# A change to a kernel

A Trainium2 kernel in raw Bass. Each change is traced through the code before it is run; then its result is given, and at the end why.

## The inputs

From the reference program:

~~~python
kernel_name = 'mk_decoder_preln_d1_seqx_r4_0e5453'
~~~

The reference program's inputs, by name, type and shape:

~~~text
x: float32 [8, 512, 256]
ctx_1024: float32 [8, 512, 256]
L0_attn_W_A: float32 [16, 256]
L0_attn_W_V: float32 [256, 256]
L0_attn_W_O: float32 [256, 256]
L0_attn_b_O: float32 [256]
L0_xattn_WK: float32 [256, 256]
L0_xattn_WV: float32 [256, 256]
L0_xattn_WQ: float32 [256, 256]
L0_ffn_router_w: float32 [256, 16]
L0_ffn_wg_r: float32 [16, 256, 64]
L0_ffn_wu_r: float32 [16, 256, 64]
L0_ffn_wd_r: float32 [16, 64, 256]
L0_ffn_wg_s: float32 [2, 256, 128]
L0_ffn_wu_s: float32 [2, 256, 128]
L0_ffn_wd_s: float32 [2, 128, 256]
~~~

## The kernel

This version passes the check below. Parts that the changes do not touch are left out, as marked.

~~~python
from contextlib import ExitStack
import concourse.bass as bass
from concourse import mybir
P = 128
ALU = mybir.AluOpType
ACT = mybir.ActivationFunctionType
AX = mybir.AxisListType
F32 = mybir.dt.float32
F16 = mybir.dt.float16
BF16 = mybir.dt.bfloat16
U32 = mybir.dt.uint32
I32 = mybir.dt.int32
B, S, E = 8, 512, 256
H, D = 16, 16
NE, MR = 16, 64
C = S // P
K2 = E // P
NSH = 2
PAIRS = NE * MR // P
MID = NSH + PAIRS
PAD = P
ZROW = PAD + S
EPS = 1e-5
NEG = -1e30
SLOTS = 3
X_H = 256.0
X_W = 64.0
X_Z = 4096.0
X_V = 16.0
X_MIX = 64.0
X_QK = 1024.0
# ... lines 32 to 41 stand in the diff
class Signal:
    def __init__(self, sem, per_round, before=0):
        self.sem, self.per_round, self.before = sem, per_round, before
    def at(self, n, count):
        return n * self.per_round + (count + self.before)
class Banks:
    def __init__(self, order, banks, ready, taken):
# ... lines 49 to 52 left out
        self.ready, self.taken = Signal(ready, n, n), Signal(taken, n, n)
    def bank(self, use):
        return self.banks[self.order.index(use) % 2]
    def is_ready(self, it, use):
        return self.ready.at(it, self.order.index(use) + 1)
    def was_ready(self, it, use):
        return self.ready.at(it, self.order.index(use) + 1 - len(self.order))
    def is_taken(self, it, use):
        return self.taken.at(it, self.order.index(use) + 1)
    def is_free(self, it, use):
        return self.taken.at(it, self.order.index(use) - 1)
    def reach(self, eng, signal, it, use=None):
        key = (id(eng), signal is self.ready)
        at = self.reached.get(key, 0)
        to = len(self.order) if use is None else self.order.index(use)
        if to > at:
            eng.wait_ge(signal.sem, signal.at(it, at))
            eng.sem_inc(signal.sem, to - at)
        self.reached[key] = 0 if use is None else to + 1
    def fill(self, pe, it, use):
        self.reach(pe, self.ready, it, use)
        pe.wait_ge(self.taken.sem, self.is_free(it, use))
    def take(self, dve, it, use):
        self.reach(dve, self.taken, it, use)
    def begin(self, eng, signal, use):
        eng.sem_inc(signal.sem, self.order.index(use))
        self.reached[(id(eng), signal is self.ready)] = self.order.index(use)
# ... lines 80 to 83 left out
def decoder_layer(nc, x, ctxT, wa, wv, wo, bo, wq, wk, wvx, rw, gu_s, wd_s, gu_r, wd_r, out):
    with ExitStack() as ctx:
        def sb(name, shape, dt=F32):
            return ctx.enter_context(nc.sbuf_tensor(name, shape, dt))
        def bank(name, shape=(P, 512), dt=F32):
            return ctx.enter_context(nc.psum_tensor(name, list(shape), dt))
        def sem(name):
            return ctx.enter_context(nc.semaphore(name))
        def sig(name, per_batch, before=0):
            return Signal(sem(name), per_batch, before)
        w_a = sb("w_a", [P, 2, K2, H], F16)
        w_v = sb("w_v", [P, 2, K2, E], F16)
        w_o = sb("w_o", [P, 2, K2, E], F16)
        w_q = sb("w_q", [P, 2, K2, E], F16)
        w_k = sb("w_k", [P, 2, K2, E], F16)
        w_qk = sb("w_qk", [P, 2, K2, E], F16)
        w_vx = sb("w_vx", [P, 2, K2, E], F16)
        w_r = sb("w_r", [P, 2, K2, NE], F16)
        w_gu = sb("w_gu", [P, 2, K2, 2 * MID * P], F16)
        w_d = sb("w_d", [P, 2, MID, E], F16)
        NS, NR = 2 * NSH * P, 2 * PAIRS * P
        ident = sb("ident", [P, P])
        ident16 = sb("ident16", [P, P], BF16)
# ... lines 107 to 113 stand in the diff
        x_in = sb("x_in", [P, C, E])
        x_bo = sb("x_bo", [P, C, E])
        h1 = sb("h1", [P, C, E])
        h1T = sb("h1T", [P, 2, K2, S], F16)
        z_nmax = sb("z_nmax", [H, 1])
        z_bias = sb("z_bias", [H, 1])
        z_exp = sb("z_exp", [H, S])
        z_sum = sb("z_sum", [H, 1])
        z_rsum = sb("z_rsum", [H, 1])
        z_norm = sb("z_norm", [H, S])
        z_parts = sb("z_parts", [H, 2, S], F16)
        toep = sb("toep", [P, 2, H, S], F16)
        val = sb("val", [P, 2, C, E], F16)
        cT_in = sb("cT_in", [P, K2, S])
        cT = sb("cT", [P, 2, K2, S], F16)
        mix = sb("mix", [P, C, E])
        mixT = sb("mixT", [P, 2, K2, S], F16)
        vx = sb("vx", [P, 2, C, E], F16)
        qT = sb("qT", [P, 2, K2, S], F16)
        x_res = sb("x_res", [P, C, E])
        h2 = sb("h2", [P, C, E])
        h2T = sb("h2T", [P, 2, K2, S], F16)
# ... lines 136 to 140 left out
        prob = sb("prob", [P, 2, S])
        probT = sb("probT", [P, 2, 2, S], F16)
        h3 = sb("h3", [P, C, E])
        x_out = sb("x_out", [P, C, E])
        h3T = sb("h3T", [P, 2, K2, S], F16)
        logit = sb("logit", [P, C, NE])
# ... lines 147 to 149 left out
        l_shift = sb("l_shift", [P, C, NE])
        l_exp = sb("l_exp", [P, C, NE])
        e2_in = sb("e2_in", [P, C])
        e2 = sb("e2", [P, C])
# ... lines 154 to 166 stand in the diff
        mean_var = [sb(f"mean_var{n}", [P, C, 2]) for n in range(3)]
        var_eps = [sb(f"var_eps{n}", [P, C]) for n in range(3)]
        rstd = [sb(f"rstd{n}", [P, C]) for n in range(3)]
        loads = [
# ... lines 171 to 176 left out
            ("rw", rw, w_r, K2, NE),
            ("gu_s", gu_s, w_gu[:, :, :, 0:NS], K2, NS),
            ("wd_s", wd_s, w_d[:, :, 0:NSH], NSH, E),
            ("gu_r", gu_r, w_gu[:, :, :, NS:NS + NR], K2, NR),
            ("wd_r", wd_r, w_d[:, :, NSH:MID], PAIRS, E),
        ]
        names = [n for n, *_ in loads]
        EARLY, MIDDLE = names.index("wk") + 1, names.index("rw")
        borrowed = {"gu_s": (x_out, 0), "wd_s": (h3, 0), "wo": (h3, 2), "wvx": (x_res, 0)}
        stage = sb("stage", [P, sum(k * n for name, _, _, k, n in loads if name not in borrowed)])
        staged, at = {}, 0
        for name, _, _, k, n in loads:
            if name in borrowed:
                buffer, c = borrowed[name]
                flat = buffer[:, c:c + k * n // E].rearrange("p c e -> p (c e)")
            else:
# ... lines 193 to 202 stand in the diff
        w_lo = sem("w_lo")
        qk_product = sem("qk_product")
        qk_hi = sem("qk_hi")
        qk_lo = sem("qk_lo")
        const_made = sem("const_made")
# ... lines 208 to 243 left out
        x_kept = sig("x_kept", 1, 1)
        logit_copied = sig("logit_copied", 1)
        topped = sig("topped", 1)
# ... lines 247 to 257 stand in the diff
        y_taken = sig("y_taken", 1, 2)
        def hold(eng, signal, value):
            eng.wait_ge(signal.sem, value)
            eng.sem_inc(held[eng.engine], 1)
        def backwards(row):
            return row.rearrange("p (c t) -> p c t", t=P)[:, :, ::-1]
# ... lines 264 to 272 stand in the diff
            iteration(B, False, True, True, False)
            iteration(B + 1, False, False, True, False)
        block = ctx.enter_context(nc.Block())
        @block.sync
        def _(sp):
            def load_x(b):
                sp.wait_ge(h_ready[0].sem, h_ready[0].at(b, 0))
                sp.wait_ge(x_biased.sem, x_biased.at(b, 0))
                sp.dma_start(x_in[:], x[b].rearrange("(c p) e -> p c e", p=P)).then_inc(x_loaded.sem, 16)
            def load_context(b):
                sp.wait_ge(c_split.sem, c_split.at(b, 0))
                sp.dma_start(cT_in[:], ctxT[b].rearrange("(k p) s -> p k s", p=P)).then_inc(c_loaded.sem, 16)
            load_x(0)
            for n, (name, src, _, _, _) in enumerate(loads):
                sp.dma_start(staged[name], src.rearrange("(k p) n -> p k n", p=P)).then_inc(w_loaded[n], 16)
                if name == "wk":
                    sp.dma_start(b_o[:], bo.partition_broadcast(P)).then_inc(bo_loaded, 16)
                    load_context(0)
            sp.wait_ge(const_made, 1)
            for b in range(B):
                sp.dma_start(z_dram[b, :, 0:PAD], zeros16[:]).then_inc(pads_stored, 16)
            sp.wait_ge(pads_stored, 16 * B)
            def iteration(it, f, m, d, n):
                if f:
                    sp.wait_ge(z_split.sem, z_split.at(it, 1))
                    sp.dma_start(z_dram[it, :, PAD:ZROW].rearrange("(a h) s -> h a s", a=2),
# ... lines 299 to 304 stand in the diff
                        sp.wait_ge(mix_ready.sem, mix_ready.at(it - 1, 2))
                    for a in range(2):
                        src = z_dram[it, a * H:(a + 1) * H, PAD - P + 1:ZROW]
                        skewed = bass.AP(src.tensor, src.offset, [[1, P], [ZROW, H], [1, S]])
                        sp.dma_start(toep[:, a], skewed).then_inc(toep_loaded.sem, 16)
                if n:
                    if m:
                        load_x(it + 1)
                    load_context(it + 1)
# ... lines 314 to 339 stand in the diff
            pool.sem_inc(x_kept.sem, 1)
            pool.sem_inc(mid_split.sem, MID)
            pool.wait_ge(bo_loaded, 16)
            def reciprocal_deviation(b, n):
                hold(pool, aggr_done[n], aggr_done[n].at(b, 1))
                pool.tensor_scalar(var_eps[n][:], mean_var[n][:, :, 1], EPS, X_H ** -2, ALU.add,
                                   ALU.mult).then_inc(eps_added[n].sem, 1)
                pool.wait_ge(eps_added[n].sem, eps_added[n].at(b, 1))
                pool.tensor_tensor(rstd[n][:], var_eps[n][:], minus_half[:], ALU.pow).then_inc(rstd_done[n].sem, 1)
            def part_mid(b, j):
                pool.wait_ge(mid_hi.sem, mid_hi.at(b, j + 1))
                pool.tensor_tensor(mid[:, 1, j % SLOTS], gated[:, j % SLOTS], mid[:, 0, j % SLOTS],
                                   ALU.subtract).then_inc(mid_split.sem, 1)
# ... lines 353 to 356 left out
            def part_context_columns(b, k):
                pool.wait_ge(c_hi.sem, c_hi.at(b, k + 1))
                pool.tensor_tensor(cT[:, 1, k], cT_in[:, k], cT[:, 0, k], ALU.subtract).then_inc(c_split.sem, 1)
            def iteration(it, f, m, d, n):
                if f and not m:
                    add_bias(it)
                if f:
                    if it is not 0:
                        pool.wait_ge(z_stored.sem, z_stored.at(it, 0))
                    hold(pool, score.taken, score.is_taken(it, "z"))
                    pool.tensor_scalar(z_norm[:], z_exp[:], z_rsum[:], X_Z, ALU.mult, ALU.mult)\
                        .then_inc(z_scaled.sem, 1)
                    hold(pool, z_scaled, z_scaled.at(it, 1))
                    pool.tensor_copy(z_parts[:, 0], z_norm[:]).then_inc(z_scaled.sem, 1)
                    pool.wait_ge(z_scaled.sem, z_scaled.at(it, 2))
                    pool.tensor_tensor(z_parts[:, 1], z_norm[:], z_parts[:, 0], ALU.subtract).then_inc(z_split.sem, 1)
                if d:
                    pool.wait_ge(h_ready[2].sem, h_ready[2].at(it - 2, 1))
                    hold(pool, y_stored, y_stored.at(it - 2, 0))
                    pool.tensor_copy(x_out[:], x_res[:]).then_inc(x_kept.sem, 1)
                if m:
                    reciprocal_deviation(it - 1, 1)
                if f and m:
                    pool.wait_ge(rows.taken.sem, rows.is_taken(it, "o2"))
                    add_bias(it)
                for j in range(MID):
                    if d:
# ... lines 384 to 393 stand in the diff
        def _(act):
            act.sem_inc(mix_taken.sem, 2)
            act.sem_inc(y_stored.sem, 16)
            def part_weights(some):
                for n in some:
                    name, _, dst, _, _ = loads[n]
                    act.wait_ge(w_loaded[n], 16)
                    act.activation(dst[:, 0], staged[name], ACT.Copy, scale=X_W).then_inc(w_hi, 1)
            def part_product():
                for k in range(K2):
                    act.wait_ge(qk_product, k + 1)
                    act.activation(w_qk[:, 0, k], wide[:, k, 0:E], ACT.Copy,
                                   scale=X_QK / (X_W * X_W * 16)).then_inc(qk_hi, 1)
            def part_turned(it, b, dst, hi, use, scale=1.0, reverse=False):
                for k in range(K2):
                    act.wait_ge(turned.ready.sem, turned.is_ready(it, f"{use}.{k}"))
                    src = turned.bank(f"{use}.{k}")[:]
                    act.activation(dst[:, 0, k], backwards(src) if reverse else src, ACT.Copy,
                                   scale=scale).then_inc(hi.sem, 1)
            def take_mix(b, g):
                act.wait_ge(mix_ready.sem, mix_ready.at(b, g + 1))
                act.activation(mix[:, :, P * g:P * g + P].rearrange("p c (h d) -> p h c d", d=D),
                               wide[:, g].rearrange("p (h c d) -> p h c d", c=C, d=D),
                               ACT.Copy, scale=X_MIX / (X_Z * X_V)).then_inc(mix_taken.sem, 1)
            def part_values(it, b, c):
                act.wait_ge(rows.ready.sem, rows.is_ready(it, f"v{c}"))
                act.activation(val[:, 0, c:c + 2].rearrange("p c e -> p (c e)"), rows.bank(f"v{c}")[:], ACT.Copy,
                               scale=X_V / (X_H * X_W)).then_inc(val_hi.sem, 1)
            def part_context(it, b, c):
                act.wait_ge(rows.ready.sem, rows.is_ready(it, f"x{c}"))
                act.activation(vx[:, 0, c:c + 2].rearrange("p c e -> p (c e)"), rows.bank(f"x{c}")[:], ACT.Copy,
                               scale=X_VX / X_W).then_inc(vx_hi.sem, 1)
# ... lines 426 to 430 left out
            def exp_scores(it, b, c):
                act.wait_ge(score_maxed.sem, score_maxed.at(b, c + 1))
                n = P * (c + 1)
                act.activation(prob[:, c % 2, 0:n], score.bank(f"s{c}")[:, 0:n], ACT.Exp, bias=s_bias[:, c:c + 1],
                               scale=1 / (X_Q * X_H), accum_out=s_sum[:, c:c + 1]).then_inc(prob_ready.sem, 1)
            def part_prob(it, b, c):
                act.wait_ge(turned.ready.sem, turned.is_ready(it, f"pt{c}"))
                n = P * (c + 1)
                act.activation(probT[:, 0, c % 2, 0:n], turned.bank(f"pt{c}")[:, 0:n], ACT.Copy,
                               scale=X_P).then_inc(probT_hi.sem, 1)
            def tanh(it, b, j):
                act.wait_ge(mid_split.sem, mid_split.at(b, j + 1 - SLOTS))
                act.wait_ge(score.ready.sem, score.is_ready(it, f"g{j}"))
# ... lines 444 to 453 stand in the diff
                    act.wait_ge(z_maxed.sem, z_maxed.at(it, 2))
                    act.activation(z_exp[:], backwards(score.bank("z")[0:H, :]), ACT.Exp, bias=z_bias[:],
# ... lines 456 to 466 stand in the diff
                    part_turned(it, it - 1, mixT, mixT_hi, "mix")
                if f:
                    part_values(it, it, 2)
                if m:
                    part_context(it, it - 1, 0)
                    part_context(it, it - 1, 2)
                    for k in range(K2):
                        act.wait_ge(q_ready.sem, q_ready.at(it - 1, k + 1))
                        act.activation(qT[:, 0, k], wide[:, k], ACT.Copy, scale=X_Q / X_QK).then_inc(q_hi.sem, 1)
                if d:
                    tanh(it, it - 2, 0)
                if m:
                    part_turned(it, it - 1, h2T, h2T_hi, "h2")
# ... lines 480 to 485 left out
                for j in range(2, MID):
# ... lines 487 to 495 left out
                if m:
                    part_turned(it, it - 1, h3T, h3T_hi, "h3")
                if d:
                    part_mid(it - 2, MID - 1)
# ... lines 500 to 509 left out
        def _(dve):
            turned.begin(dve, turned.taken, "h1.0")
            for banks in (score, rows):
                dve.sem_inc(banks.taken.sem, len(banks.order))
            for n in range(3):
                dve.sem_inc(h_ready[n].sem, 1)
            dve.sem_inc(q_split.sem, 2)
            dve.sem_inc(y_taken.sem, 2)
            def part_weights(some):
                for n in some:
                    name, _, dst, _, _ = loads[n]
                    dve.wait_ge(w_hi, n + 1)
                    dve.scalar_tensor_tensor(dst[:, 1], staged[name], X_W, dst[:, 0], ALU.mult,
                                             ALU.subtract).then_inc(w_lo, 1)
            def part_product():
                for k in range(K2):
                    dve.wait_ge(qk_hi, k + 1)
                    dve.scalar_tensor_tensor(w_qk[:, 1, k], wide[:, k, 0:E], X_QK / (X_W * X_W * 16), w_qk[:, 0, k],
                                             ALU.mult, ALU.subtract).then_inc(qk_lo, 1)
# ... lines 529 to 536 left out
            def normalise(b, it, n, src, dst):
                if it is not -1:
                    dve.wait_ge(turned.ready.sem, turned.was_ready(it, f"h{n + 1}.1"))
# ... lines 540 to 544 left out
            def part_turned(it, b, dst, hi, use, reverse=False):
                for k in range(K2):
# ... lines 547 to 549 left out
                    dve.tensor_tensor(dst[:, 1, k], backwards(src) if reverse else src, dst[:, 0, k],
                                      ALU.subtract).then_inc(turned.taken.sem, 1)
            def part_values(it, b, c):
                rows.take(dve, it, f"v{c}")
                dve.wait_ge(val_hi.sem, val_hi.at(b, c // 2 + 1))
                dve.scalar_tensor_tensor(val[:, 1, c:c + 2].rearrange("p c e -> p (c e)"), rows.bank(f"v{c}")[:],
                                         X_V / (X_H * X_W), val[:, 0, c:c + 2].rearrange("p c e -> p (c e)"),
                                         ALU.mult, ALU.subtract).then_inc(rows.taken.sem, 1)
            def part_context(it, b, c):
                rows.take(dve, it, f"x{c}")
                dve.wait_ge(vx_hi.sem, vx_hi.at(b, c // 2 + 1))
                dve.scalar_tensor_tensor(vx[:, 1, c:c + 2].rearrange("p c e -> p (c e)"), rows.bank(f"x{c}")[:],
                                         X_VX / X_W, vx[:, 0, c:c + 2].rearrange("p c e -> p (c e)"),
                                         ALU.mult, ALU.subtract).then_inc(rows.taken.sem, 1)
            def score_max(it, b, c):
                score.take(dve, it, f"s{c}")
                dve.wait_ge(score.ready.sem, score.is_ready(it, f"s{c}"))
                dve.reduce_max(s_nmax[:, c:c + 1], score.bank(f"s{c}")[:, 0:P * (c + 1)], AX.X,
                               negate=True).then_inc(row_max.sem, 1)
                dve.wait_ge(row_max.sem, row_max.at(b, c + 1))
                dve.tensor_scalar(s_bias[:, c:c + 1], s_nmax[:, c:c + 1], 1 / (X_Q * X_H), None,
                                  ALU.mult).then_inc(score_maxed.sem, 1)
            def score_sum(it, b, c):
                dve.wait_ge(prob_ready.sem, prob_ready.at(b, c + 1))
                dve.tensor_scalar(s_scaled[:, c:c + 1], s_sum[:, c:c + 1], X_P * X_VX, None,
                                  ALU.mult).then_inc(prob_scaled.sem, 1)
                dve.wait_ge(prob_scaled.sem, prob_scaled.at(b, c + 1))
                dve.reciprocal(s_rsum[:, c:c + 1], s_scaled[:, c:c + 1]).then_inc(score.taken.sem, 1)
            def part_prob(it, b, c):
                turned.take(dve, it, f"pt{c}")
                dve.wait_ge(probT_hi.sem, probT_hi.at(b, c + 1))
                n = P * (c + 1)
                dve.scalar_tensor_tensor(probT[:, 1, c % 2, 0:n], turned.bank(f"pt{c}")[:, 0:n], X_P,
                                         probT[:, 0, c % 2, 0:n], ALU.mult, ALU.subtract).then_inc(turned.taken.sem, 1)
            def attended(it, c):
                rows.take(dve, it, f"p{c}")
                dve.wait_ge(score.taken.sem, score.is_taken(it, f"s{c}"))
                dve.wait_ge(rows.ready.sem, rows.is_ready(it, f"p{c}"))
                dve.scalar_tensor_tensor(x_res[:, c], rows.bank(f"p{c}")[:, 0:E], s_rsum[:, c:c + 1], x_res[:, c],
                                         ALU.mult, ALU.add).then_inc(rows.taken.sem, 1)
            def gate(it, b, j):
                to = gated[:, j % SLOTS]
                score.take(dve, it, f"g{j}")
                rows.take(dve, it, f"u{j}")
                dve.wait_ge(tanh_done.sem, tanh_done.at(b, j + 1))
# ... lines 595 to 616 stand in the diff
                dve.tensor_scalar(logit[:], rows.bank("logit")[:, 0:C * NE].rearrange("p (c e) -> p c e", c=C),
                                  1 / (X_H * X_W), None, ALU.mult).then_inc(rows.taken.sem, 1)
                hold(dve, rows.taken, rows.is_taken(it, "logit"))
                for c in range(C):
# ... lines 621 to 626 left out
                dve.tensor_tensor(e2_in[:], top[:, :, 1], top[:, :, 0], ALU.subtract).then_inc(shifted.sem, 1)
                dve.tensor_tensor(l_shift[:], logit[:], top[:, :, 0:1].to_broadcast([P, C, NE]),
                                  ALU.subtract).then_inc(shifted.sem, 1)
                dve.wait_ge(top_found.sem, top_found.at(b, 1))
                dve.tensor_copy(top_f[:], top_i[:, :, 0:2]).then_inc(weighed.sem, 1)
            def weigh(b):
                dve.wait_ge(l_exped.sem, l_exped.at(b, 2))
                dve.reduce_sum(l_sum[:], l_exp[:], AX.X).then_inc(weighed.sem, 1)
                dve.tensor_scalar(w_one[:], e2[:], 1.0, None, ALU.add).then_inc(weighed.sem, 1)
# ... lines 636 to 656 stand in the diff
                if f:
                    score.take(dve, it, "z")
                    dve.wait_ge(score.ready.sem, score.is_ready(it, "z"))
                    dve.reduce_max(z_nmax[:], score.bank("z")[0:H, :], AX.X, negate=True).then_inc(z_maxed.sem, 1)
                    dve.wait_ge(z_maxed.sem, z_maxed.at(it, 1))
                    dve.tensor_scalar(z_bias[:], z_nmax[:], D ** -0.5 / (X_H * X_W), None,
                                      ALU.mult).then_inc(z_maxed.sem, 1)
                if d:
                    route(it, it - 2)
                if f:
                    dve.wait_ge(z_exped.sem, z_exped.at(it, 1))
                    dve.reciprocal(z_rsum[:], z_sum[:]).then_inc(score.taken.sem, 1)
# ... lines 669 to 672 left out
                if m:
                    part_turned(it, it - 1, mixT, mixT_hi, "mix")
                if f:
                    part_values(it, it, 2)
                if m:
# ... lines 678 to 680 left out
                    for c in range(0, C, 2):
                        rows.take(dve, it, f"o{c}")
                        dve.wait_ge(rows.ready.sem, rows.is_ready(it, f"o{c}"))
                        dve.scalar_tensor_tensor(x_res[:, c:c + 2],
                                                 rows.bank(f"o{c}")[:].rearrange("p (c e) -> p c e", c=2),
                                                 1 / (X_MIX * X_W), x_bo[:, c:c + 2], ALU.mult,
                                                 ALU.add).then_inc(rows.taken.sem, 1)
# ... lines 688 to 693 stand in the diff
                                                 ALU.subtract).then_inc(q_split.sem, 1)
# ... lines 695 to 710 stand in the diff
                        score_sum(it, it - 1, c)
                for j in range(2, MID):
                    if d:
                        gate(it, it - 2, j)
                    if m:
# ... lines 716 to 722 left out
                        if j == 6:
                            hold(dve, rows.taken, rows.is_taken(it, "p3"))
                            statistics(it - 1, 2, x_res)
# ... lines 726 to 733 stand in the diff
                    part_turned(it, it - 1, h3T, h3T_hi, "h3")
                if n:
                    part_turned(it, it + 1, h1T, h1T_hi, "h1", reverse=True)
                if d:
                    dve.wait_ge(x_kept.sem, x_kept.at(it - 2, 1))
                    dve.wait_ge(y_ready.sem, y_ready.at(it - 2, 1))
                    for g in range(2):
                        last = dve.scalar_tensor_tensor(
                            x_out[:, 2 * g:2 * g + 2], wide[:, g].rearrange("p (c e) -> p c e", c=2),
                            1 / (X_MID * X_W), x_out[:, 2 * g:2 * g + 2], ALU.mult, ALU.add)
# ... lines 744 to 750 stand in the diff
            part_turned(-1, 0, h1T, h1T_hi, "h1", reverse=True)
            turned.reach(dve, turned.taken, -1)
            part_product()
            part_weights(range(EARLY, MIDDLE))
            iteration(0, True, False, False, True)
            part_weights(range(MIDDLE, len(loads)))
            iterations(dve, iteration)
        @block.tensor
        def _(pe):
            turned.begin(pe, turned.ready, "h1.0")
# ... lines 761 to 767 stand in the diff
                    for c in range(C):
                        last = pe.transpose(turned.bank(f"{use}.{k}")[:, P * c:P * c + P], src[:, c, P * k:P * k + P],
                                            ident[:])
                    last.then_inc(turned.ready.sem, 1)
            def project(it, use, src, w):
                rows.fill(pe, it, use)
                for c in range(2):
                    at = P * (int(use[-1]) + c)
                    for k in range(K2):
                        last = three_passes(pe, rows.bank(use)[:, E * c:E * c + E], parts(src, k, slice(at, at + P)),
                                            parts(w, k, slice(None)), start=(k == 0), stop=(k == K2 - 1))
                last.then_inc(rows.ready.sem, 1)
            def toeplitz(it, b, g):
                if g == 0:
                    pe.wait_ge(toep_loaded.sem, toep_loaded.at(b, 32))
                    pe.wait_ge(rows.taken.sem, rows.is_taken(it - 1, "v2"))
# ... lines 784 to 792 left out
            def scores(it, c):
                n = P * (c + 1)
                to = score.bank(f"s{c}")
                score.fill(pe, it, f"s{c}")
                for k in range(K2):
                    three_passes(pe, to[:, 0:n], parts(qT, k, slice(P * c, P * c + P)), parts(h2T, k, slice(0, n)),
                                 start=(k == 0), stop=False, skip_group_check=True)
                pe.matmul(to[:, n - P:n], ident16[:], future[:], start=False, stop=True,
                          skip_group_check=True).then_inc(score.ready.sem, 1)
            def turn_probs(it, b, c):
                turned.fill(pe, it, f"pt{c}")
                pe.wait_ge(prob_ready.sem, prob_ready.at(b, c + 1))
                for t in range(c + 1):
                    last = pe.transpose(turned.bank(f"pt{c}")[:, P * t:P * t + P], prob[:, c % 2, P * t:P * t + P],
                                        ident[:])
                last.then_inc(turned.ready.sem, 1)
            def attend(it, c):
                rows.fill(pe, it, f"p{c}")
                pe.wait_ge(turned.taken.sem, turned.is_taken(it, f"pt{c}"))
                for t in range(c + 1):
                    last = three_passes(pe, rows.bank(f"p{c}")[:, 0:E], parts(probT, c % 2, slice(P * t, P * t + P)),
                                        parts(vx, t, slice(None)), start=(t == 0), stop=(t == c))
                last.then_inc(rows.ready.sem, 1)
            def gate_up(it, j):
                for at, banks, use in ((0, score, f"g{j}"), (P, rows, f"u{j}")):
                    banks.fill(pe, it, use)
                    for k in range(K2):
                        last = three_passes(pe, banks.bank(use)[:],
# ... lines 821 to 833 stand in the diff
                    last = three_passes(pe, wide[:, c // 2, E * (c % 2):E * (c % 2) + E],
                                        parts(mid, j % SLOTS, slice(P * c, P * c + P)), parts(w_d, j, slice(None)),
                                        start=(j == 0 and c % 2 == 0), stop=(j == MID - 1), skip_group_check=True)
                if j == MID - 1:
                    last.then_inc(y_ready.sem, 1)
            def iteration(it, f, m, d, n):
                if d:
                    rows.fill(pe, it, "logit")
                    pe.wait_ge(turned.taken.sem, turned.is_taken(it - 1, "h3.1"))
                    for c in range(C):
                        for k in range(K2):
                            last = three_passes(pe, rows.bank("logit")[:, NE * c:NE * c + NE],
                                                parts(h3T, k, slice(P * c, P * c + P)), parts(w_r, k, slice(None)),
                                                start=(k == 0), stop=(k == K2 - 1))
                    last.then_inc(rows.ready.sem, 1)
                if f:
                    score.fill(pe, it, "z")
                    pe.wait_ge(turned.taken.sem, turned.is_taken(it - 1, "h1.1"))
                    for k in range(K2):
                        last = three_passes(pe, score.bank("z")[0:H, :], parts(w_a, k, slice(None)),
                                            parts(h1T, k, slice(None)), start=(k == 0), stop=(k == K2 - 1))
                    last.then_inc(score.ready.sem, 1)
# ... lines 856 to 860 left out
                if m:
                    pe.wait_ge(mix_taken.sem, mix_taken.at(it - 1, 2))
                    turn(it, "mix", mix)
                if f:
                    project(it, "v2", h1T, w_v)
                if m:
                    pe.wait_ge(c_split.sem, c_split.at(it - 1, K2))
                    project(it, "x0", cT, w_vx)
                    pe.wait_ge(turned.taken.sem, turned.is_taken(it, "mix.1"))
# ... lines 870 to 875 stand in the diff
                                                parts(cT, k, slice(None)), start=(k == 0), stop=(k == K2 - 1))
# ... lines 877 to 892 stand in the diff
                    scores(it, 0)
                if d:
                    if not m:
# ... lines 896 to 899 left out
                for j in range(2, MID):
# ... lines 901 to 909 left out
                    if d and j < MID - 1:
                        down(it - 2, j - 1)
                if m:
                    pe.wait_ge(h_ready[2].sem, h_ready[2].at(it - 1, 1))
                    turn(it, "h3", h3)
                if d:
                    down(it - 2, MID - 2)
                if n:
                    pe.wait_ge(h_ready[0].sem, h_ready[0].at(it + 1, 1))
                    turn(it, "h1", h1)
                if d:
                    down(it - 2, MID - 1)
                for banks in (turned, score, rows):
                    banks.reach(pe, banks.ready, it)
# ... lines 924 to 926 left out
            pe.wait_ge(w_lo, EARLY)
# ... lines 928 to 934 left out
            pe.wait_ge(w_lo, MIDDLE)
            iteration(1, True, True, False, True)
            pe.wait_ge(w_lo, len(loads))
# ... lines 938 to 975 left out
~~~

## The check

Each version is built for the chip and then run in the instruction-level simulator with its race detector on. The run must end, and the outputs must be finite and agree with the reference within bounds. A version can fail by a data race, a semaphore race, a deadlock, NaN or inf, wrong values, a read of memory that it has not written, or a refusal by the build. The simulator fills memory that was never written with NaN and refuses most reads of bytes that still belong to an earlier tile.

## Change 1, to the kernel above

~~~diff
--- before.py
+++ after.py
@@ -32,10 +32,8 @@
 X_Q = 256.0
 X_VX = 16.0
 X_P = 4096.0
-X_COMB = 512.0
 X_MID = 16.0
-TURNED = (["mix.0", "mix.1", "h2.0", "h2.1", "combT", "cb2", "pt0", "cb3", "pt1", "cb4", "pt2", "cb5", "pt3"]
-          + ["cb6", "cb7", "cb8", "cb9", "h3.0", "h3.1", "h1.0", "h1.1", "none"])
+TURNED = ["mix.0", "mix.1", "combT", "h2.0", "h2.1", "pt0", "pt1", "pt2", "pt3", "h3.0", "h3.1", "h1.0", "h1.1", "none"]
 SCORE = ["z", "g0", "g1", "s0", "s1", "g2", "s2", "g3", "s3", "g4", "g5", "g6", "g7", "g8", "g9", "none"]
 ROWS = (["logit", "v0", "v2", "x0", "o0", "o2", "x2", "u0", "u1", "u2", "u3", "p0", "u4", "p1", "u5", "p2"]
         + ["u6", "p3", "u7", "u8", "u9", "none"])
@@ -107,7 +105,6 @@
         future = sb("future", [P, P], BF16)
         expert_no_i = sb("expert_no_i", [P, NE], I32)
         expert_no = sb("expert_no", [P, NE])
-        spread = sb("spread", [NE, PAIRS, P], F16)
         zeros16 = sb("zeros16", [2 * H, PAD], F16)
         minus_half = sb("minus_half", [P, C])
         b_o = sb("b_o", [P, E])
@@ -154,13 +151,12 @@
         l_sum = sb("l_sum", [P, C])
         w_one = sb("w_one", [P, C])
         w_den = sb("w_den", [P, C])
-        w_scaled = sb("w_scaled", [P, C])
         w_1 = sb("w_1", [P, C])
         w_2 = sb("w_2", [P, C])
         comb1 = sb("comb1", [P, C, NE])
         comb2 = sb("comb2", [P, C, NE])
         comb = sb("comb", [P, C, NE])
-        combT = sb("combT", [NE, 2, S], F16)
+        combT = sb("combT", [NE, S])
         gated = sb("gated", [P, SLOTS, S])
         mid = sb("mid", [P, 2, SLOTS, S], F16)
         stats = [sb(f"stats{n}", [P, C, 6]) for n in range(3)]
@@ -193,10 +189,12 @@
                 flat = stage[:, at:at + k * n]
                 at += k * n
             staged[name] = flat.rearrange("p (k n) -> p k n", k=k)
+        comb_rows = stage[:, 0:PAIRS * S].rearrange("p (q s) -> p q s", q=PAIRS)
         turned = Banks(TURNED, [bank(f"turned{k}") for k in range(2)], sem("turned_ready"), sem("turned_taken"))
         score = Banks(SCORE, [bank(f"score{k}") for k in range(2)], sem("score_ready"), sem("score_taken"))
         rows = Banks(ROWS, [bank(f"rows{k}") for k in range(2)], sem("rows_ready"), sem("rows_taken"))
         wide = bank("wide", [P, 2, 512])
+        comb_dram = nc.dram_tensor("comb_scratch", [NE, S], F32, kind="Internal").ap()
         z_dram = nc.dram_tensor("z_scratch", [B, 2 * H, ZROW], F16, kind="Internal").ap()
         w_loaded = [sem(f"loaded_{n}") for n, *_ in loads]
         w_hi = sem("w_hi")
@@ -247,11 +245,12 @@
         top_found = sig("top_found", 1)
         shifted = sig("shifted", 2)
         l_exped = sig("l_exped", 2)
-        weighed = sig("weighed", 9)
-        combT_hi = sig("combT_hi", 1)
+        weighed = sig("weighed", 8)
+        comb_stored = sig("comb_stored", 16)
+        comb_loaded = sig("comb_loaded", 16 * 4)
         tanh_done = sig("tanh_done", MID)
-        gated_done = sig("gated_done", NSH)
-        comb_done = sig("comb_done", PAIRS)
+        opened = sig("opened", PAIRS)
+        gated_done = sig("gated_done", MID)
         mid_hi = sig("mid_hi", MID)
         mid_split = sig("mid_split", MID, MID)
         y_ready = sig("y_ready", 1)
@@ -264,9 +263,10 @@
         def parts(t, *index):
             return [t[(slice(None), a, *index)] for a in range(2)]
         def iterations(eng, iteration, start=1):
-            if start == 0:
+            if start <= 0:
                 iteration(0, True, False, False, True)
-            iteration(1, True, True, False, True)
+            if start <= 1:
+                iteration(1, True, True, False, True)
             with eng.Fori(2, B - 1) as it:
                 iteration(it, True, True, True, True)
             iteration(B - 1, True, True, True, False)
@@ -299,6 +299,16 @@
                                  z_parts[:]).then_inc(z_stored.sem, 16)
                 if n and not m:
                     load_x(it + 1)
+                if d:
+                    sp.wait_ge(turned.taken.sem, turned.is_taken(it, "combT"))
+                    sp.dma_start(comb_dram, combT[:]).then_inc(comb_stored.sem, 16)
+                    sp.wait_ge(comb_stored.sem, comb_stored.at(it - 2, 16))
+                    for at in range(0, PAIRS, PAIRS // 2):
+                        for g in range(2):
+                            rows_of = bass.AP(comb_dram.tensor, comb_dram.offset + (2 * at + g) * S,
+                                              [[0, MR], [2 * S, PAIRS // 2], [1, S]])
+                            sp.dma_start(comb_rows[MR * g:MR * g + MR, at:at + PAIRS // 2], rows_of)\
+                                .then_inc(comb_loaded.sem, 16)
                 if f:
                     sp.wait_ge(z_stored.sem, z_stored.at(it, 16))
                     if m:
@@ -314,26 +324,25 @@
                 if d:
                     sp.wait_ge(y_taken.sem, y_taken.at(it - 2, 1))
                     sp.dma_start(out[it - 2].rearrange("(c p) e -> p c e", p=P), x_out[:]).then_inc(y_stored.sem, 16)
-            iterations(sp, iteration, 0)
+            iteration(0, True, False, False, True)
+            iteration(1, True, True, False, True)
+            sp.wait_ge(w_lo, len(loads))
+            iterations(sp, iteration, 2)
             sp.wait_ge(y_stored.sem, y_stored.at(B, 0))
         @block.gpsimd
         def _(pool):
             pool.memset(zeros16[:], 0.0).then_inc(const_made, 1)
             pool.memset(ident[:], 0.0).then_inc(const_made, 1)
             pool.memset(future[:], 0.0).then_inc(const_made, 1)
-            pool.memset(spread[:], 0.0).then_inc(const_made, 1)
             pool.memset(minus_half[:], -0.5).then_inc(const_made, 1)
             pool.iota(expert_no_i[:], pattern=[[1, NE]], base=0, channel_multiplier=0).then_inc(const_made, 1)
-            pool.wait_ge(const_made, 6)
+            pool.wait_ge(const_made, 5)
             pool.affine_select(out=ident[:], in_=ident[:], compare_op=ALU.not_equal, fill=1.0, base=0,
                                pattern=[[-1, P]], channel_multiplier=1).then_inc(const_made, 1)
             pool.affine_select(out=future[:], in_=future[:], compare_op=ALU.is_ge, fill=NEG, base=0,
                                pattern=[[-1, P]], channel_multiplier=1).then_inc(const_made, 1)
-            spread4 = spread[:].rearrange("e q (g m) -> e q g m", g=2)
-            pool.affine_select(out=spread4, in_=spread4, compare_op=ALU.not_equal, fill=1.0, base=0,
-                               pattern=[[-2, PAIRS], [-1, 2], [0, MR]], channel_multiplier=1).then_inc(const_made, 1)
             pool.tensor_copy(expert_no[:], expert_no_i[:]).then_inc(const_made, 1)
-            pool.wait_ge(const_made, 10)
+            pool.wait_ge(const_made, 8)
             pool.tensor_copy(ident16[:], ident[:]).then_inc(const_made, 1)
             pool.sem_inc(x_biased.sem, 1)
             pool.sem_inc(c_split.sem, K2)
@@ -384,10 +393,10 @@
                         part_mid(it - 2, j)
                     if f and j in (2, 3):
                         part_context_columns(it, j - 2)
+                    if n and j == 4:
+                        reciprocal_deviation(it + 1, 0)
                     if m and j == 5:
                         reciprocal_deviation(it - 1, 2)
-                    if n and j == 7:
-                        reciprocal_deviation(it + 1, 0)
             reciprocal_deviation(0, 0)
             iterations(pool, iteration, 0)
         @block.scalar
@@ -444,10 +453,7 @@
                 act.activation(gated[:, j % SLOTS], score.bank(f"g{j}")[:], ACT.Tanh,
                                scale=0.5 / (X_H * X_W)).then_inc(tanh_done.sem, 1)
             def part_mid(b, j):
-                if j < NSH:
-                    act.wait_ge(gated_done.sem, gated_done.at(b, j + 1))
-                else:
-                    act.wait_ge(comb_done.sem, comb_done.at(b, j - NSH + 1))
+                act.wait_ge(gated_done.sem, gated_done.at(b, j + 1))
                 act.activation(mid[:, 0, j % SLOTS], gated[:, j % SLOTS], ACT.Copy).then_inc(mid_hi.sem, 1)
             def iteration(it, f, m, d, n):
                 if f:
@@ -456,11 +462,12 @@
                                    scale=D ** -0.5 / (X_H * X_W), accum_out=z_sum[:]).then_inc(z_exped.sem, 1)
                 if m:
                     take_mix(it - 1, 0)
-                    take_mix(it - 1, 1)
                 if d:
                     act.wait_ge(shifted.sem, shifted.at(it - 2, 2))
                     act.activation(e2[:], e2_in[:], ACT.Exp).then_inc(l_exped.sem, 1)
                     act.activation(l_exp[:], l_shift[:], ACT.Exp).then_inc(l_exped.sem, 1)
+                if m:
+                    take_mix(it - 1, 1)
                 if f:
                     part_values(it, it, 0)
                 if m:
@@ -595,22 +602,15 @@
                 dve.scalar_tensor_tensor(to, to, 1.0, score.bank(f"g{j}")[:], ALU.add,
                                          ALU.mult).then_inc(score.taken.sem, 1)
                 dve.wait_ge(score.taken.sem, score.is_taken(it, f"g{j}"))
+                if j >= NSH:
+                    dve.wait_ge(comb_loaded.sem, comb_loaded.at(b, 32 if j - NSH < PAIRS // 2 else 64))
+                    dve.tensor_tensor(to, to, comb_rows[:, j - NSH], ALU.mult).then_inc(opened.sem, 1)
+                    dve.wait_ge(opened.sem, opened.at(b, j - NSH + 1))
                 dve.wait_ge(rows.ready.sem, rows.is_ready(it, f"u{j}"))
-                scale = X_MID / (2 * (X_H * X_W) ** 2)
-                if j < NSH:
-                    dve.scalar_tensor_tensor(to, to, scale, rows.bank(f"u{j}")[:], ALU.mult,
-                                             ALU.mult).then_inc(rows.taken.sem, 1)
-                    dve.wait_ge(rows.taken.sem, rows.is_taken(it, f"u{j}"))
-                    dve.sem_inc(gated_done.sem, 1)
-                else:
-                    dve.scalar_tensor_tensor(to, to, scale / X_COMB, rows.bank(f"u{j}")[:], ALU.mult,
-                                             ALU.mult).then_inc(rows.taken.sem, 1)
-                    dve.wait_ge(rows.taken.sem, rows.is_taken(it, f"u{j}"))
-                    turned.take(dve, it, f"cb{j}")
-                    dve.wait_ge(turned.ready.sem, turned.is_ready(it, f"cb{j}"))
-                    dve.tensor_tensor(to, to, turned.bank(f"cb{j}")[:], ALU.mult).then_inc(turned.taken.sem, 1)
-                    dve.wait_ge(turned.taken.sem, turned.is_taken(it, f"cb{j}"))
-                    dve.sem_inc(comb_done.sem, 1)
+                dve.scalar_tensor_tensor(to, to, X_MID / (2 * (X_H * X_W) ** 2), rows.bank(f"u{j}")[:], ALU.mult,
+                                         ALU.mult).then_inc(rows.taken.sem, 1)
+                dve.wait_ge(rows.taken.sem, rows.is_taken(it, f"u{j}"))
+                dve.sem_inc(gated_done.sem, 1)
             def route(it, b):
                 rows.take(dve, it, "logit")
                 dve.wait_ge(rows.ready.sem, rows.is_ready(it, "logit"))
@@ -636,21 +636,23 @@
                 dve.wait_ge(weighed.sem, weighed.at(b, 3))
                 dve.scalar_tensor_tensor(w_den[:], l_sum[:], 1e-9, w_one[:], ALU.mult, ALU.add).then_inc(weighed.sem, 1)
                 dve.wait_ge(weighed.sem, weighed.at(b, 4))
-                dve.tensor_scalar(w_scaled[:], w_den[:], 1 / X_COMB, None, ALU.mult).then_inc(weighed.sem, 1)
+                dve.reciprocal(w_1[:], w_den[:]).then_inc(weighed.sem, 1)
                 dve.wait_ge(weighed.sem, weighed.at(b, 5))
-                dve.reciprocal(w_1[:], w_scaled[:]).then_inc(weighed.sem, 1)
+                dve.tensor_tensor(w_2[:], w_1[:], e2[:], ALU.mult).then_inc(weighed.sem, 1)
                 dve.wait_ge(weighed.sem, weighed.at(b, 6))
-                dve.tensor_tensor(w_2[:], w_1[:], e2[:], ALU.mult).then_inc(weighed.sem, 1)
-                dve.wait_ge(weighed.sem, weighed.at(b, 7))
                 for c in range(C):
                     dve.tensor_scalar(comb1[:, c], expert_no[:], top_f[:, c, 0:1], w_1[:, c:c + 1],
                                       ALU.is_equal, ALU.mult)
                     last = dve.tensor_scalar(comb2[:, c], expert_no[:], top_f[:, c, 1:2], w_2[:, c:c + 1],
                                              ALU.is_equal, ALU.mult)
                 last.then_inc(weighed.sem, 1)
-                dve.wait_ge(weighed.sem, weighed.at(b, 8))
+                dve.wait_ge(weighed.sem, weighed.at(b, 7))
                 dve.tensor_tensor(comb[:], comb1[:], comb2[:], ALU.add).then_inc(weighed.sem, 1)
-            def normalise_x(it, b):
+            def take_comb(it):
+                turned.take(dve, it, "combT")
+                dve.wait_ge(turned.ready.sem, turned.is_ready(it, "combT"))
+                dve.tensor_copy(combT[:], turned.bank("combT")[0:NE, :]).then_inc(turned.taken.sem, 1)
+            def x_statistics(b):
                 dve.wait_ge(x_loaded.sem, x_loaded.at(b, 16))
                 statistics(b, 0, x_in)
             def iteration(it, f, m, d, n):
@@ -688,6 +690,8 @@
                     hold(dve, rows.taken, rows.is_taken(it, "o2"))
                     statistics(it - 1, 1, x_res)
                     part_context(it, it - 1, 2)
+                    if d:
+                        take_comb(it)
                     for k in range(K2):
                         dve.wait_ge(q_hi.sem, q_hi.at(it - 1, k + 1))
                         dve.scalar_tensor_tensor(qT[:, 1, k], wide[:, k], X_Q / X_QK, qT[:, 0, k], ALU.mult,
@@ -695,16 +699,12 @@
                     normalise(it - 1, it, 1, x_res, h2)
                 if d:
                     gate(it, it - 2, 0)
+                    if not m:
+                        take_comb(it)
                 if m:
                     part_turned(it, it - 1, h2T, h2T_hi, "h2")
                 if d:
                     gate(it, it - 2, 1)
-                    turned.take(dve, it, "combT")
-                    dve.wait_ge(turned.ready.sem, turned.is_ready(it, "combT"))
-                    dve.tensor_copy(combT[:, 0], turned.bank("combT")[0:NE, :]).then_inc(combT_hi.sem, 1)
-                    dve.wait_ge(combT_hi.sem, combT_hi.at(it - 2, 1))
-                    dve.tensor_tensor(combT[:, 1], turned.bank("combT")[0:NE, :], combT[:, 0],
-                                      ALU.subtract).then_inc(turned.taken.sem, 1)
                 if m:
                     for c in range(2):
                         score_max(it, it - 1, c)
@@ -726,8 +726,8 @@
                         if j == 7:
                             normalise(it - 1, it, 2, x_res, h3)
                     if n:
-                        if j == 7:
-                            normalise_x(it, it + 1)
+                        if j == 5:
+                            x_statistics(it + 1)
                         if j == 8:
                             normalise(it + 1, it, 0, x_in, h1)
                 if m:
@@ -744,7 +744,7 @@
                     last.then_inc(y_taken.sem, 1)
                 for banks in (turned, score, rows):
                     banks.reach(dve, banks.taken, it)
-            normalise_x(-1, 0)
+            x_statistics(0)
             part_weights(range(2))
             normalise(0, -1, 0, x_in, h1)
             part_weights(range(2, EARLY))
@@ -761,7 +761,7 @@
             for banks in (score, rows):
                 pe.sem_inc(banks.ready.sem, len(banks.order))
             pe.sem_inc(q_ready.sem, 2)
-            pe.wait_ge(const_made, 11)
+            pe.wait_ge(const_made, 9)
             def turn(it, use, src):
                 for k in range(K2):
                     turned.fill(pe, it, f"{use}.{k}")
@@ -821,13 +821,12 @@
                                             parts(w_gu, k, slice(2 * P * j + at, 2 * P * j + at + P)),
                                             parts(h3T, k, slice(None)), start=(k == 0), stop=(k == K2 - 1))
                     last.then_inc(banks.ready.sem, 1)
-                if j >= NSH:
-                    turned.fill(pe, it, f"cb{j}")
-                    pe.wait_ge(turned.taken.sem, turned.is_taken(it, "combT"))
-                    for a in range(2):
-                        last = pe.matmul(turned.bank(f"cb{j}")[:], spread[:, j - NSH, :], combT[:, a, :],
-                                         start=(a == 0), stop=(a == 1))
-                    last.then_inc(turned.ready.sem, 1)
+            def turn_comb(it):
+                turned.fill(pe, it, "combT")
+                pe.wait_ge(weighed.sem, weighed.at(it - 2, 8))
+                for c in range(C):
+                    last = pe.transpose(turned.bank("combT")[0:NE, P * c:P * c + P], comb[:, c], ident[:])
+                last.then_inc(turned.ready.sem, 1)
             def down(b, j):
                 pe.wait_ge(mid_split.sem, mid_split.at(b, j + 1))
                 for c in range(C):
@@ -870,6 +869,8 @@
                     project(it, "o0", mixT, w_o)
                     project(it, "o2", mixT, w_o)
                     project(it, "x2", cT, w_vx)
+                    if d:
+                        turn_comb(it)
                     for h in range(K2):
                         for k in range(K2):
                             last = three_passes(pe, wide[:, h], parts(w_qk, k, slice(P * h, P * h + P)),
@@ -877,16 +878,13 @@
                         last.then_inc(q_ready.sem, 1)
                 if d:
                     gate_up(it, 0)
+                    if not m:
+                        turn_comb(it)
                 if m:
                     pe.wait_ge(h_ready[1].sem, h_ready[1].at(it - 1, 1))
                     turn(it, "h2", h2)
                 if d:
                     gate_up(it, 1)
-                    turned.fill(pe, it, "combT")
-                    pe.wait_ge(weighed.sem, weighed.at(it - 2, 9))
-                    for c in range(C):
-                        last = pe.transpose(turned.bank("combT")[0:NE, P * c:P * c + P], comb[:, c], ident[:])
-                    last.then_inc(turned.ready.sem, 1)
                 if m:
                     pe.wait_ge(q_split.sem, q_split.at(it - 1, 2))
                     pe.wait_ge(turned.taken.sem, turned.is_taken(it, "h2.1"))
~~~

### Trace

1. Inventory, in diff order.
   - TURNED shrinks to 14 uses, with combT at index 2. X_COMB, `spread` and `w_scaled` go.
   - combT becomes fp32 [NE, S].
   - `comb_rows` is a view of `stage[:, 0:PAIRS*S]`. `comb_dram` is one [NE, S] scratch.
   - `weighed` is 8 per batch. `comb_stored` is 16, `comb_loaded` 64, `opened` 8 and `gated_done` 10.
   - SP gains a store and four loads, a w_lo wait, and a start at 2.
   - Pool constants are renumbered, and `reciprocal_deviation(it + 1, 0)` moves to j == 4.
   - ACT's `part_mid` waits once, and its Exps move ahead of `take_mix(.., 1)`.
   - DVE `gate`, `weigh`, `take_comb` and `x_statistics` (j == 5) change.
   - PE gets `turn_comb` after x2, and the cb matmuls go.

2. Turned order. Indices: mix.0 0, mix.1 1, combT 2, h2.0 3, h2.1 4, pt0-pt3 5-8, h3 9-10, h1 11-12, none 13.
   - PE with m and d turns mix, then combT, then h2, the list's order. DVE does the same, because `take_comb` stands after `part_context(.., 2)` and before h2's part_turned.
   - In iteration B+1 (only d), `reach` skips two uses on each side.
   - Fourteen is even, so bank parity holds between iterations. `begin` adds 11, and at(-1, c) = -14 + c + 14 = c, which is consistent.
   - `fill` for combT waits for count 1, meaning mix.0 is taken.

3. Constants. Five first-stage increments meet `wait_ge(const_made, 5)`. Two affine_selects and a copy make 8, and ident16 makes 9. PE waits 9, so this balances.

4. `weighed`. top_f, l_sum and w_one give 3, w_den 4, reciprocal 5, w_2 6, the last comb2 7 and comb 8. PE waits `weighed.at(it - 2, 8)`. Each read has its wait (3, 4, 5, 6, 7). Removing the X_COMB factor in w_1 matches dropping `scale / X_COMB` in the gate.

5. Do the stage bytes still hold weights when comb_rows is written? PAIRS*S = 8*512 = 4096 floats per partition, and gu_r alone stages 2*2048 = 4096, so the view fits but overlaps staged weights. SP issues `sp.wait_ge(w_lo, len(loads))` before iteration 2, the first with d. DVE's w_lo increments follow w_hi, so both readers of each staged weight are done. DVE makes the last w_lo before its iteration 1 and needs nothing from SP past that wait. No cycle and no overlap in time.

6. Mapping. For at = 4, g = 1 the source offset is (8+1)*S with step 2S over 4, giving experts 9, 11, 13, 15. The destination is partitions 64..127 and pairs 4..7, so pair q holds expert 2q+g. That equals what `spread` selected. The zero-stride dim is on the source, where a repeat is allowed. The DRAM read follows `sp.wait_ge(comb_stored.sem, comb_stored.at(it - 2, 16))`, the full increment of the only store into `comb_dram` in flight.

7. Reuse at the next iteration. combT is rewritten by `take_comb(it+1)` on DVE after gates 6..9 waited for 64 in `it`. Every load, and the store before them, has then landed. comb_rows reads are closed by `dve.wait_ge(opened.sem, ...)`. SP's next store waits for the new combT to be taken, which is after those waits. The single-buffered scratch and combT are covered once 64 is reached, the view once the `opened` waits have passed too.

8. Does SP stall into a cycle? It waits for combT taken in `it`, which DVE reaches before gate 0. The PE side needs weigh, which needs ACT's Exps. These now come after `take_mix(.., 0)` only, an earlier point. SP then reaches the toep loads and load_x(it+1), whose x_biased comes from Pool after o2. toep_loaded appears to be used one iteration later, but the toeplitz call is left out.

9. Pool at j == 4 waits for aggr_done[0], which DVE makes at j == 5 after gate 5. gate 5 needs tanh(5), which needs mid_split for 5+1-3 = 3 parts. Pool has done parts 0..4 by then. x_statistics(it+1) needs x_loaded(it+1), and SP issues load_x before load_context and before its y_taken wait. Pool's next hold, at j == 5, is met by DVE's j == 6 statistics, in the same order. No deadlock here.

10. gated_done. DVE increments once per j after `rows.is_taken(it, f"u{j}")`, and ACT waits for j+1, ten per batch. The new multiply has two SBUF inputs, both from partition 0. The following scalar_tensor_tensor has one PSUM input. Both are legal.

11. The partial wait on comb_loaded. For batch b = 0 SP issues, with no wait between them:
    - D0 (at 0, g 0)
    - D1 (at 0, g 1)
    - D2 (at 4, g 0)
    - D3 (at 4, g 1)

    Each ends in `.then_inc(comb_loaded.sem, 16)` on the same semaphore. gate(2) waits `comb_loaded.at(b, 32 if j - NSH < PAIRS // 2 else 64)`, that is 32, then reads comb_rows[:, 0], which D0 and D1 write.

12. Can 32 be reached without D0 and D1? All four are in flight together. The Trainium skill's DMA page says completion is not FIFO per issuing engine, and that in-flight DMAs sharing a semaphore let a later one's increments fill an earlier one's count. Some of D2's increments, with some of D0's and D1's, can make 32 with D1 still writing partitions 64..127. Does another line order D1 before D2? The SP loop has none between the four dma_start calls. Is the earlier comb_stored wait enough? It only orders the store before all of them. So the wait for 32 can be met by different sets of increments. The same happens in a middle batch, b = 3: wait 224, base 192, four unordered contributors.

13. Compare the other DMA waits. w_loaded has one semaphore per load, toep_loaded is waited at the full 32 for both copies, and pads_stored at the full 16*B. Only comb_loaded is waited halfway through an unordered group. gate(6) onward waits for 64, which is sound.

14. Weighing. Counts, bank order, mapping, stage reuse and SP's progress all close. The halfway wait at 32 among four unordered increments does not. The fault is structural, first met in iteration 2 at gate(2). A data race on comb_rows is its consequence, but the ambiguous wait comes first. The remaining doubt is whether the detector treats DMAs of one queue as ordered. The forecast is a semaphore race on comb_loaded.

Verdict before the run: it fails with a semaphore race (chance of passing: 22 in 100).

### Result

The version failed with a semaphore race.

~~~text
SemaphoreRace: DVE (I-1585) waits for semaphore $178 comb_loaded >= 32, which can be met by SP (I-129) (incremented it to 16), SP (I-130) (incremented it to 32) and also by SP (I-131) (incremented it to 48), SP (I-132) (incremented it to 64): on hardware the wait may pass after either.
~~~

## Trying a fix

Steps 11 and 12 found this fault. DVE's I-1585 is `gate`'s wait for `comb_loaded` >= 32. SP's I-129 and I-130 (16, 32) are the at = 0 loads, I-131 and I-132 (48, 64) the at = 4 loads. Each half needs its own semaphore.

~~~diff
--- before.py
+++ after.py
@@ -248,5 +248,5 @@
         weighed = sig("weighed", 8)
         comb_stored = sig("comb_stored", 16)
-        comb_loaded = sig("comb_loaded", 16 * 4)
+        comb_loaded = [sig(f"comb_loaded{n}", 16 * 2) for n in range(2)]
         tanh_done = sig("tanh_done", MID)
         opened = sig("opened", PAIRS)
@@ -309,5 +309,5 @@
                                               [[0, MR], [2 * S, PAIRS // 2], [1, S]])
                             sp.dma_start(comb_rows[MR * g:MR * g + MR, at:at + PAIRS // 2], rows_of)\
-                                .then_inc(comb_loaded.sem, 16)
+                                .then_inc(comb_loaded[at // (PAIRS // 2)].sem, 16)
                 if f:
                     sp.wait_ge(z_stored.sem, z_stored.at(it, 16))
@@ -604,5 +604,6 @@
                 dve.wait_ge(score.taken.sem, score.is_taken(it, f"g{j}"))
                 if j >= NSH:
-                    dve.wait_ge(comb_loaded.sem, comb_loaded.at(b, 32 if j - NSH < PAIRS // 2 else 64))
+                    loaded = comb_loaded[(j - NSH) // (PAIRS // 2)]
+                    dve.wait_ge(loaded.sem, loaded.at(b, 32))
                     dve.tensor_tensor(to, to, comb_rows[:, j - NSH], ALU.mult).then_inc(opened.sem, 1)
                     dve.wait_ge(opened.sem, opened.at(b, j - NSH + 1))
~~~

Each semaphore now gets exactly two increments of 16 per batch, and `gate` waits for the full 32 of its half. The next batch's loads follow DVE's `take_comb`, which stands after all these waits, so no later increment can fill the count. One more semaphore is needed; the message's number 178 leaves room below 256. The remaining risk is a second fault behind the first, perhaps in the moved statistics or the reused stage bytes. Chance of passing: 77 in 100.

The patched version passed the check.

The pass confirms that two signals, each waited for at its full 32 per batch, close the race, and that the build accepts one more semaphore; the patched version was not run on a chip. The patch cures the fault. The try's "Each half needs its own semaphore" is stricter than the rule: with one semaphore, the at = 4 loads would also be safe if SP issued them only after waiting for the at = 0 loads' 32; that form was not run. The early start of pairs 0 to 3 is kept, and nothing of the change is given up. The three hunks were tested only together. Neither the moved statistics nor the reused stage bytes failed in the simulator.

## Why change 1 failed

The rule is on the Trainium skill's DMA page: completion is not FIFO per issuing engine, and DMAs in flight on one semaphore can fill each other's count. Before the change no DMA stood here: PE spread `combT` by matmul, and `gate` waited for `turned.ready`. A chip could be harmed: the multiply by `comb_rows[:, j - NSH]` could read old bytes. The page records such stale reads on trn2; this kernel was not run there.

The trace in hindsight. The forecast was right. Steps 11 and 12 decided it; for batch 3 the base 192 and the wait 224 recount correctly. Step 2 is false in "`reach` skips two uses on each side": in iteration B+1 two are skipped before combT and, at the closing `reach`, 14 - 3 = 11 more, 13 in all, which does not affect order or parity. Step 8 is false for iteration B+1 in "which DVE reaches before gate 0": without m, `take_comb(it)` stands after `gate(it, it - 2, 0)` and `turn_comb(it)` after `gate_up(it, 0)`; gate 0 does not wait for `comb_loaded`, so no cycle follows. Step 8 also left the toeplitz timing on left-out lines. The result settles step 14's doubt for this case: the detector does not take the increments of these four loads, all on SP's queue, as ordered for the wait. The patched version keeps the rest of the change, so in the simulator the closures of steps 5, 7 and 9, and the absence of a cycle in step 8, hold.

To carry over. When several DMAs increment one semaphore and a consumer waits for part of the total, list every increment that the wait does not count. Each must be ordered after the wait or after the increments that the wait counts; where one is ordered after neither, order it so, wait for the full count, or give each group its own semaphore.
